# A change to a kernel

A Trainium2 kernel in raw Bass. Each change is traced through the code before it is run; then its result is given, and at the end why.

## The inputs

From the reference program:

~~~python
kernel_name = 'mk_audio_tower_d1_tok_audfeat512_r4_81dd2d'
~~~

The reference program's inputs, by name, type and shape:

~~~text
x: float32 [32, 125, 24]
L0_tok_W: float32 [128, 120]
L0_tok_b: float32 [128]
L0_tok_gamma: float32 [128]
L0_tok_beta: float32 [128]
L0_attn_Wq: float32 [128, 128]
L0_attn_bq: float32 [128]
L0_attn_Wk: float32 [128, 128]
L0_attn_bk: float32 [128]
L0_attn_Wv: float32 [128, 128]
L0_attn_bv: float32 [128]
L0_attn_Wo: float32 [128, 128]
L0_attn_bo: float32 [128]
L0_ffn_gate_w: float32 [16, 128]
L0_ffn_re_w1: float32 [16, 128, 512]
L0_ffn_re_b1: float32 [16, 512]
L0_ffn_re_w2: float32 [16, 512, 128]
L0_ffn_re_b2: float32 [16, 128]
L0_ffn_se_w1: float32 [2, 128, 512]
L0_ffn_se_b1: float32 [2, 512]
L0_ffn_se_w2: float32 [2, 512, 128]
L0_ffn_se_b2: float32 [2, 128]
~~~

## The kernel

This version passes the check below. Parts that the changes do not touch are left out, as marked.

~~~python
from contextlib import ExitStack
import concourse.bass as bass
from concourse import mybir
P = 128
F32 = mybir.dt.float32
ALU = mybir.AluOpType
ACT = mybir.ActivationFunctionType
AX = mybir.AxisListType
COLUMNS = [("tok_b", 1), ("tok_gamma", 1), ("tok_beta", 1), ("bk", 1), ("bq", 2),
           ("parity", 2), ("b1", 8), ("bv", 1)]
WIDE = [("wk", 128), ("wq", 128), ("wv", 128), ("wo", 128), ("gate", 16), ("ident", 128), ("head_of", 8),
        ("before", 128), ("every", 128), ("before_e", 256), ("numbers", 136), ("item_no", 128),
        ("region_at", 16), ("region_0", 16)]
ROWS = [("bo", 128), ("ones", 128)]
def spans(groups):
    at, out = 0, {}
    for name, width in groups:
        out[name] = (at, at + width)
        at += width
    return out, at
def count(n, most):
    if isinstance(n, int):
        return None if n <= 0 else min(n, most)
    return n
def build(nc, xT, tok_w, columns, wide, rows, re_w1, re_w2, se_w1, se_w2, re_b2, se_b2, re_b1, spare, out):
    D, B, T = xT.shape
    CTX = tok_w.shape[0] // D
    S = T - CTX + 1
    C = tok_w.shape[1]
    H, DH = 8, 16
    HP = 2 * DH
    G = H * HP // P
    E, _, F = re_w1.shape
    SH = se_w1.shape[0]
    EX = E + SH
    FB = F // P
    K = 4
    CB = 4
    NCH = B // CB
    QR = P // CB
    CW = CB * S
    N = B * S
    TS = P
    NT = (K * N + E * (TS - 1)) // TS
    WE = F + FB + FB * C
    U = 16
    R = 8
    PRE = 8
    GS = 4
    CAP = N + TS
    NULL_AT = E * CAP
    SPARE = 16
    WU = F + FB
    GATE_AT = 14
    NG = B // GS
    RANK_B = GATE_AT + GS - 6
    IN_LOOP = (B - 1 - RANK_B) // GS + 1
    LOW = S // 16 * 16
    MAGIC = 12582912.0
    BN_EPS = LN_EPS = 1e-5
    ATT_EPS = 1e-6
# ... lines 62 to 64 left out
    with ExitStack() as ctx:
        def sb(name, shape):
            return ctx.enter_context(nc.sbuf_tensor(name, shape, F32))
        def sem(name):
            return ctx.enter_context(nc.semaphore(name))
# ... lines 70 to 93 left out
        eps_col = sb("eps_col", [S, 1])
        xlnt = sb("xlnt", [P, 2, S])
        w_flat = sb("w_flat", [P, 34 * S])
        w_t = w_flat[:, 0:4 * WU].rearrange("p (n w) -> p n w", n=4)
# ... lines 98 to 101 left out
        hg_t = sb("hg_t", [P, 4, FB, TS])
        k_t = hg_t[:, :, :, :].rearrange("p n f t -> p (n f t)")[:, 0:4 * S].rearrange("p (n s) -> p n s", n=4)
        kden = sb("kden", [S, 2, H])
        krec = sb("krec", [S, 4, H])
        top_s = sb("top_s", [S, 4, H])
        q_t = sb("q_t", [P, 4, G, S])
        pad_v = sb("pad_v", [P, 4 * H * HP])
        v_pad = pad_v[0:S, :].rearrange("s (n h d) -> s n h d", n=4, h=H)
# ... lines 110 to 115 left out
        BE = B * E
# ... lines 117 to 132 left out
        place = ctx.enter_context(nc.sbuf_tensor("place", [S, B, 8], mybir.dt.uint32))
# ... lines 134 to 147 left out
        tile_step = sb("tile_step", [S, E])
        tail_at = sb("tail_at", [S, E])
        slot_f = sb("slot_f", [S, K, GS])
        slot_u = ctx.enter_context(nc.sbuf_tensor("slot_u", [S, K, B], mybir.dt.uint32))
        ids_u = ctx.enter_context(nc.sbuf_tensor("ids_u", [S, K, B], mybir.dt.uint32))
        tail_u = ctx.enter_context(nc.sbuf_tensor("tail_u", [1, E], mybir.dt.int32))
        tile_e = sb("tile_e", [1, NT])
        tile_row = sb("tile_row", [1, NT])
        tile_u = ctx.enter_context(nc.sbuf_tensor("tile_u", [1, NT], mybir.dt.int32))
        row_u = ctx.enter_context(nc.sbuf_tensor("row_u", [1, NT], mybir.dt.int32))
        b2_sb = store[:, 0:CB * C].rearrange("p (n c) -> p n c", n=CB)
        xg_ids = xg[:, :, :].bitcast(mybir.dt.uint32)
        yg = pad_v[:, 0:R * C].rearrange("p (n c) -> p n c", n=R)
        back = w_all[:, :, :].rearrange("p e w -> p (e w)")[0:S, 0:B * K * C].rearrange("s (b k c) -> s b k c", b=B, k=K)
        ordered = nc.dram_tensor("ordered", [NULL_AT + SPARE * TS, C + 1], F32, kind="Internal").ap()
        results = nc.dram_tensor("results", [K * N + 2 * SPARE * TS, C], F32, kind="Internal").ap()
        ident = wide_sb[:, wide_at["ident"][0]:wide_at["ident"][1]]
        ident_s = ident[0:S, 0:S]
        wk = wide_sb[:, wide_at["wk"][0]:wide_at["wk"][1]]
        wq = wide_sb[:, wide_at["wq"][0]:wide_at["wq"][1]]
        wv = wide_sb[:, wide_at["wv"][0]:wide_at["wv"][1]]
        wo = wide_sb[:, wide_at["wo"][0]:wide_at["wo"][1]]
        gate_w = wide_sb[:, wide_at["gate"][0]:wide_at["gate"][1]]
        head_of = wide_sb[:, wide_at["head_of"][0]:wide_at["head_of"][1]]
        before = wide_sb[0:S, wide_at["before"][0]:wide_at["before"][0] + S]
        every = wide_sb[0:S, wide_at["every"][0]:wide_at["every"][0] + S]
        before_e = wide_sb[0:S, wide_at["before_e"][0]:wide_at["before_e"][1]].rearrange("p (e f) -> p e f", e=E)
        numbers = wide_sb[:, wide_at["numbers"][0]:wide_at["numbers"][1]]
        item_no = wide_sb[0:S, wide_at["item_no"][0]:wide_at["item_no"][1]].rearrange("s (k b) -> s k b", k=K)
        region_at = wide_sb[0:S, wide_at["region_at"][0]:wide_at["region_at"][1]]
        region_0 = wide_sb[0:S, wide_at["region_0"][0]:wide_at["region_0"][1]]
        bo = rows_sb[0:1, row_at["bo"][0]:row_at["bo"][1]]
        ones = rows_sb[0:1, row_at["ones"][0]:row_at["ones"][0] + S]
        def column(name, n=0):
            at = col_at[name][0] + n
            return cols_sb[:, at:at + 1]
        ps = ctx.enter_context(nc.psum_tensor("ps", [P, 8, 512], F32))
        PT0, PT1, MA, MD = 4, 5, 6, 7
        V_AT, KS_AT, PR_AT, LG_AT = 0, C, 2 * C, 3 * C
        X_AT = 2 * S
        RK_AT = LG_AT + CB * E
        frames_in = [sem("frames_in0"), sem("frames_in1")]
        tokw_in = sem("tokw_in")
        params_in = sem("params_in")
        w_in = sem("w_in")
        stored = sem("stored")
        pads_zero = sem("pads_zero")
        tok_psum = sem("tok_psum")
        tok_sb = sem("tok_sb")
        tok_stats = sem("tok_stats")
        bn_step = sem("bn_step")
        bn_var = sem("bn_var")
        bn_log = sem("bn_log")
        bn_std = sem("bn_std")
        yt_sb = sem("yt_sb")
        y_psum = sem("y_psum")
        y_sb = sem("y_sb")
        y_stats = sem("y_stats")
        var1 = sem("var1")
        exp_table = sem("exp_table")
        rstd1_ok = sem("rstd1_ok")
        ln1_log = sem("ln1_log")
        null_in = sem("null_in")
        ln_step = sem("ln_step")
        ln_sum = sem("ln_sum")
        x_ln = sem("x_ln")
        x_t_psum = sem("x_t_psum")
        x_t_sb = sem("x_t_sb")
        bias_added = sem("bias_added")
        k_psum = sem("k_psum")
        k_sb = sem("k_sb")
        v_psum = sem("v_psum")
        ks_psum = sem("ks_psum")
        ks_read = sem("ks_read")
        ks_rec = sem("ks_rec")
        v_sb = sem("v_sb")
        s_psum = sem("s_psum")
        s_max = [sem("s_max0"), sem("s_max1")]
        s_top = [sem("s_top0"), sem("s_top1")]
        s_exp = [sem("s_exp0"), sem("s_exp1")]
        p_t_psum = [sem("p_t_psum0"), sem("p_t_psum1")]
        p_t_sb = [sem("p_t_sb0"), sem("p_t_sb1")]
        bo_psum = sem("bo_psum")
        bo_sb = sem("bo_sb")
        pv_psum = sem("pv_psum")
        o_kept = sem("o_kept")
        o_psum = sem("o_psum")
        o_rec = sem("o_rec")
        o_sb = sem("o_sb")
        o_t_psum = sem("o_t_psum")
        o_t_sb = sem("o_t_sb")
        pr_psum = sem("pr_psum")
        h2_sb = sem("h2_sb")
        h2_st = sem("h2_st")
        ln2_step = sem("ln2_step")
        var2 = sem("var2")
        ln2_log = sem("ln2_log")
        rstd2_ok = sem("rstd2_ok")
        x2_sb = sem("x2_sb")
        x2t_psum = sem("x2t_psum")
        x2t_sb = sem("x2t_sb")
        lg_psum = sem("lg_psum")
        lg_sb = sem("lg_sb")
        top_sb = sem("top_sb")
        place_sb = sem("place_sb")
        expert_sb = sem("expert_sb")
        pick_sb = sem("pick_sb")
        chosen_ok = sem("chosen_ok")
        rank_in = sem("rank_in")
        before_ok = sem("before_ok")
        ranks_psum = sem("ranks_psum")
        ranked = sem("ranked")
        hits_ok = sem("hits_ok")
        slot_sb = sem("slot_sb")
# ... lines 262 to 299 left out
        def after(eng, s, n, most=B, per=1):
            n = count(n, most)
            if n is not None:
                eng.wait_ge(s, n * per if per != 1 else n)
        def slots(slot, most, least):
            for i in range(-most, B - least):
                slot(i)
        def up_bank(c, n):
            return (6, 0, 1, 2, 3, 6, 0, 1)[n] if c == 0 else (n + 2) % 4
        def lives(b):
            return not isinstance(b, int) or 0 <= b < B
        def slots_of_tiles(eng, slot):
            cuts = [U, 3 * U, 6 * U, U + (NT - 2 - U) // U * U]
            for i in range(-2, U):
                slot(i, i % U)
            for n in range(len(cuts) - 1):
                with eng.Fori(cuts[n], cuts[n + 1] - (U - 1), U) as i:
                    for u in range(U):
                        slot(i + u, u)
            for i in range(cuts[-1], NT):
                slot(i, i % U)
        def rounds(t, r, of, first):
            return 16 * (t // of + first) if isinstance(t, int) else t * (16 // of) + (16 * first - 16 // of * r)
        def has(t):
            return not isinstance(t, int) or 0 <= t < NT
        PADS = 7
# ... lines 326 to 380 left out
        W_ALL = 16 * (E // 4 * (1 + FB) + 3)
# ... lines 382 to 393 left out
            def normalise(b):
                nc.gpsimd.tensor_scalar(x2_rows[:, b, 0:C], y_all[:, b, :], mean1[:, b:b + 1], rstd1[:, b:b + 1],
                                        ALU.subtract, ALU.mult).then_inc(x_ln, 1)
            def add_bias(b):
                pool.wait_ge(x_ln, b + 1)
                nc.gpsimd.tensor_tensor(y_all[:, b, :], y_all[:, b, :], bo_all[:, :], ALU.add).then_inc(bias_added, 1)
            def write_ids(q, k):
                if k == 0:
                    pool.wait_ge(slots_ok, q + 1)
                else:
                    pool.wait_ge(sorted_in[q % 2], 16 * GS * (q // 2 * K + k))
                seqs = slice(GS * q, GS * q + GS)
                nc.gpsimd.tensor_copy(row_ids[:, seqs, C], ids_u[:, k, seqs]).then_inc(ids_set, 1)
            def scatter(q, k, u):
                b = GS * q + u
                pool.indirect_dma_start(ordered, bass.IndirectOffsetOnAxis(ap=slot_u[:, k, b:b + 1], axis=0),
                                        x2_rows[:, b, :], None).then_inc(sorted_in[q % 2], 16)
# ... lines 411 to 427 left out
            def save(t):
                pool.wait_ge(yg_sb, t + 1)
                pool.indirect_dma_start(results, bass.IndirectOffsetOnAxis(ap=xg_ids[:, t % U, C:C + 1], axis=0),
                                        yg[:, t % R, :], None).then_inc(yg_out[t % R], 16)
            for t in range(NT):
                save(t)
            for c in range(NCH):
                pool.wait_ge(back_in[c], 32)
                for b in range(c * CB, (c + 1) * CB):
                    sc = nc.gpsimd.tensor_scalar(back[:, b, 1, :], back[:, b, 1, :], gate_v[:, 1, b:b + 1], None, ALU.mult)
                sc.then_inc(scaled_pool, 1)
        @block.tensor
        def _(pe):
            pe.wait_ge(tokw_in, 32)
            windows = frames.rearrange("p (b t) -> p b t", b=B)
            def tok_chunk(c, p):
                after(pe, tok_sb, c - 1, NCH)
                nc.tensor.matmul(ps[:, p, 0:CW], tokw_sb[:, :], windows[:, c * CB:(c + 1) * CB, 0:S],
                                 start=True, stop=True).then_inc(tok_psum, 1)
            for c in range(NCH):
                if c % (NCH // 2) == 0:
                    pe.wait_ge(frames_in[c // (NCH // 2)], 16 * CTX)
                tok_chunk(c, c % 2)
            pe.wait_ge(params_in, 32)
            for c in range(NCH):
                pe.wait_ge(yt_sb, c + 1)
                after(pe, y_sb, c - 1)
                for s in range(CB):
                    mm = nc.tensor.transpose(ps[0:S, 2 + c % 2, s * C:(s + 1) * C],
                                             yt[:, c % 2, s * S:(s + 1) * S], ident)
                mm.then_inc(y_psum, 1)
            nc.tensor.matmul(ps[0:1, MD, 0:C], column("bv"), wo, start=True, stop=False)
            nc.tensor.matmul(ps[0:1, MD, 0:C], ones[0:1, 0:1], bo, start=False, stop=True).then_inc(bo_psum, 1)
            pe.wait_ge(bo_sb, 1)
            nc.tensor.matmul(ps[0:S, MD, 0:C], ones, bo_v[:, :], start=True, stop=True).then_inc(bo_psum, 1)
            pe.wait_ge(bo_sb, 2)
            def ranks(g):
                pe.wait_ge(chosen_ok, g + 1)
                pe.wait_ge(before_ok, g + 1)
                nc.tensor.matmul(ps[0:S, MD, RK_AT:RK_AT + E], before, rank[:, :, GS - 1], start=True, stop=False)
                nc.tensor.matmul(ps[0:S, MD, RK_AT:RK_AT + E], every, before_now[:, g, :], start=False,
                                 stop=True).then_inc(ranks_psum, 1)
            def ma_free(i, last, x, k):
                for s, name, n in ((x_t_sb, "x", x), (k_sb, "k", k)):
                    if name in last or not 5 <= i < B+3:
                        after(pe, s, n)
            def md_free(i, last, p, r, s, v, l):
                for s, name, n in ((h2_sb, "p", p), (ranked, "r", r), (ks_read, "s", s), (v_sb, "v", v), (lg_sb, "l", l)):
                    if name in last or not 13 <= i < B+3:
                        if name == "l":
                            after(pe, s, n // CB, NCH)
                        elif name == "r":
                            after(pe, s, (n - RANK_B + GS - 1) // GS, IN_LOOP)
                        else:
                            after(pe, s, n)
            def pt0_free(i, last, w, a, o):
                for s, name, n in ((o_kept, "w", w), (p_t_sb[0], "a", a), (o_t_sb, "o", o)):
                    if name in last or not 8 <= i < B+5:
                        after(pe, s, n)
            def pt1_free(i, last, y, n, b):
                for s, name, n in ((x2t_sb, "y", y), (o_sb, "n", n), (p_t_sb[1], "b", b)):
                    if name in last or not 13 <= i < B+5:
                        after(pe, s, n)
            def up(c, n):
                e, fb = n // FB, n % FB
                if c > 0:
                    pe.wait_ge(f1_sb, c * SH * FB + n - 3)
                elif n == 0:
                    pe.wait_ge(w_in, W_ALL)
                    pe.wait_ge(x_t_sb, B)
                    pe.wait_ge(k_sb, B)
                elif n < 5:
                    pe.wait_ge(s_exp[(n - 1) // 2], B)
                else:
                    pe.wait_ge(f1_sb, n - 4)
                nc.tensor.matmul(ps[:, up_bank(c, n), 0:CW], w1_sb[:, e, fb * P:(fb + 1) * P],
                                 xt_all[:, bass.ts(c, CB), :], start=True, stop=True).then_inc(f1_psum, 1)
            def down(c, s):
                bank = 4 + c % 2 if c else 6
                if s == 0 and c == 0:
                    pe.wait_ge(f1_sb, 6)
                if s == 0 and c > 2:
                    pe.wait_ge(shared_sb, c - 1)
                for e in range(SH):
                    if s == 0:
                        pe.wait_ge(f1_sb, c * (SH * FB) + (e + 1) * FB)
                    for fb in range(FB):
                        mm = nc.tensor.matmul(ps[0:S, bank, s * C:(s + 1) * C], act_t[:, e, fb, s * S:(s + 1) * S],
                                              w2_sb[:, e, fb, :], start=(e == 0 and fb == 0),
                                              stop=(e == SH - 1 and fb == FB - 1))
                if s == CB - 1:
                    mm.then_inc(f2_psum, 1)
            def slot(i):
                if lives(i - 4):
                    b = i - 4
                    pe.wait_ge(x_ln, b + 1)
                    ma_free(i, "k", k=i - 4, x=i - 4)
                    nc.tensor.transpose(ps[:, MA, X_AT:X_AT + S], x2_rows[:, b, 0:C], ident_s).then_inc(x_t_psum, 1)
                if lives(i - 7):
                    b = i - 7
                    pe.wait_ge(p_t_sb[0], b + 1)
                    pe.wait_ge(v_sb, b + 1)
                    pt0_free(i, "o", o=i - 7, a=i - 6, w=i - 7)
                    for n in range(4):
                        mm = nc.tensor.matmul(ps[HP * n:HP * n + HP, PT0, 0 * S:1 * S],
                                              v_pad[:, b % 4, 0 + n, :], prob_t[:, b % 2, 0, n, :],
                                              start=True, stop=True)
                if lives(i - 8):
                    b = i - 8
                    pe.wait_ge(o_t_sb, b + 1)
                    md_free(i, "l", l=i - 12, v=i - 4, s=i - 5, p=i - 8, r=i - 8)
                    if b >= RANK_B and (b - RANK_B) % GS == 0:
                        ranks((b - RANK_B) // GS)
                    nc.tensor.matmul(ps[0:S, MD, PR_AT:PR_AT + C], o_t[:, b % 2, :], wo, start=True, stop=True).then_inc(pr_psum, 1)
                if lives(i - 7):
                    b = i - 7
                    pe.wait_ge(p_t_sb[1], b + 1)
                    pt0_free(i, "o", o=i - 7, a=i - 6, w=i - 7)
                    for n in range(4):
                        mm = nc.tensor.matmul(ps[HP * n:HP * n + HP, PT0, 1 * S:2 * S],
                                              v_pad[:, b % 4, 4 + n, :], prob_t[:, b % 2, 1, n, :],
                                              start=True, stop=True)
                    mm.then_inc(pv_psum, 1)
                if i == B + 8:
                    down(0, 1)
                if i == B + 9:
                    down(0, 2)
                    pe.wait_ge(ranked, IN_LOOP + 1)
                if i == B + 10:
                    down(0, 3)
                if i == B + 11:
                    up(1, 0)
                    up(1, 1)
                if lives(i - 12):
                    b = i - 12
                    pe.wait_ge(x2_sb, b + 1)
                    pt1_free(i, "b", b=i - 6, n=i - 7, y=i - 12)
                    nc.tensor.transpose(ps[:, PT1, 0:S], x2_rows[:, b, 0:C], ident_s).then_inc(x2t_psum, 1)
                if lives(i - 5):
                    b = i - 5
                    pe.wait_ge(k_sb, b + 1)
                    md_free(i, "pr", p=i - 7, r=i - 7, l=i - 12, v=i - 4, s=i - 5)
                    nc.tensor.matmul(ps[0:S, MD, KS_AT:KS_AT + H], k_t[:, b % 4, :], head_of, start=True, stop=True).then_inc(ks_psum, 1)
                if lives(i - 4):
                    b = i - 4
                    pe.wait_ge(x_t_sb, b + 1)
                    ma_free(i, "x", x=i - 3, k=i - 4)
                    nc.tensor.matmul(ps[:, MA, 0:S], wk, xlnt[:, b % 2, :], start=True, stop=True)
                    nc.tensor.matmul(ps[:, MA, S:2 * S], wq, xlnt[:, b % 2, :], start=True, stop=True).then_inc(k_psum, 1)
                if lives(i - 6):
                    b = i - 6
                    pe.wait_ge(s_exp[0], b + 1)
                    pt0_free(i, "w", w=i - 6, o=i - 7, a=i - 6)
                    for n in range(4):
                        mm = nc.tensor.transpose(ps[0:S, PT0, n * S:(n + 1) * S], prob[:, b % 2, 0, n, :], ident_s)
                    mm.then_inc(p_t_psum[0], 1)
                if i == B + 5:
                    up(0, 1)
                    up(0, 2)
                if lives(i - 4):
                    b = i - 4
                    pe.wait_ge(x_t_sb, b + 1)
                    md_free(i, "s", s=i - 4, p=i - 7, r=i - 7, l=i - 12, v=i - 4)
                    nc.tensor.matmul(ps[0:S, MD, V_AT:V_AT + C], xlnt[:, b % 2, :], wv, start=True, stop=True).then_inc(v_psum, 1)
                if lives(i - 7):
                    b = i - 7
                    pe.wait_ge(o_kept, b + 1)
                    pt1_free(i, "y", y=i - 11, b=i - 6, n=i - 7)
                    for g in range(G):
                        mm = nc.tensor.transpose(ps[0:S, PT1, g * P:(g + 1) * P], o_pad[:, b % 2, g, :], ident)
                    mm.then_inc(o_psum, 1)
                if i == B + 6:
                    up(0, 5)
                if lives(i - 5):
                    b = i - 5
                    pe.wait_ge(k_sb, b + 1)
                    after(pe, s_exp[0], b)
                    after(pe, s_exp[1], b)
                    for g in range(G):
                        for j in range(P // HP):
                            rows_j = slice(HP * j, HP * j + HP)
                            mm = nc.tensor.matmul(ps[0:S, j, g * S:(g + 1) * S], q_t[rows_j, b % 4, g, :], k_t[rows_j, b % 4, :],
                                                  start=True, stop=True)
                    mm.then_inc(s_psum, 1)
                if lives(i - 7):
                    b = i - 7
                    pe.wait_ge(o_sb, b + 1)
                    pt0_free(i, "a", a=i - 5, w=i - 6, o=i - 7)
                    nc.tensor.transpose(ps[:, PT0, 0:S], onorm[:, b % 2, :, :].rearrange("s h d -> s (h d)"),
                                        ident_s).then_inc(o_t_psum, 1)
                if i == B + 4:
                    up(0, 0)
                if i == B + 6:
                    up(0, 6)
                if lives(i - 6):
                    b = i - 6
                    pe.wait_ge(s_exp[1], b + 1)
                    pt1_free(i, "n", n=i - 6, y=i - 11, b=i - 6)
                    for n in range(4):
                        mm = nc.tensor.transpose(ps[0:S, PT1, n * S:(n + 1) * S], prob[:, b % 2, 1, n, :], ident_s)
                    mm.then_inc(p_t_psum[1], 1)
                if i == B + 5:
                    up(0, 3)
                    up(0, 4)
                if lives(i - 12):
                    b = i - 12
                    pe.wait_ge(x2t_sb, b + 1)
                    md_free(i, "v", v=i - 3, s=i - 4, p=i - 7, r=i - 7, l=i - 12)
                    nc.tensor.matmul(ps[0:S, MD, LG_AT + b % CB * E:LG_AT + b % CB * E + E], xt_all[:, b, :], gate_w,
                                     start=True, stop=True).then_inc(lg_psum, 1)
                if i == B + 6:
                    up(0, 7)
                if i == B + 7:
                    down(0, 0)
                if i == B + 8:
                    ranks(IN_LOOP)
            slots(slot, -4, -12)
            def totals():
                pe.wait_ge(ranked, NG)
                pe.wait_ge(before_ok, NG + 1)
                nc.tensor.matmul(ps[0:S, MD, 0:E], every, before_now[:, NG, :], start=True,
                                 stop=True).then_inc(totals_psum, 1)
            for c in range(1, PRE):
                for n in range(2 if c == 1 else 0, SH * FB):
                    up(c, n)
                    if c == 1 and n == FB - 1:
                        pe.wait_ge(lg_sb, NCH)
                        ranks(NG - 2)
                if c == 2:
# ... lines 657 to 659 left out
                if c == 1:
                    pe.wait_ge(ranked, NG - 1)
                    ranks(NG - 1)
            def slot(i, r):
                if has(i + 2):
                    t, q = i + 2, (r + 2) % U
                    pe.wait_ge(xg_in[q], rounds(t, q, U, 1))
                    if isinstance(t, int) and t == 0:
                        pe.wait_ge(ranked, NG)
                        pe.wait_ge(totals_ok, 1)
                        pe.wait_ge(shared_sb, 1)
                    after(pe, xg_sb, t - 1, NT)
                    nc.tensor.transpose(ps[:, 6 + q % 2, 0:TS], xg[:, q, 0:C], ident).then_inc(xg_psum, 1)
                if has(i + 1):
# ... lines 674 to 679 left out
                    for fb in range(FB):
                        mm = nc.tensor.matmul(ps[:, 2 + q % 2, fb * TS:(fb + 1) * TS], w_t[:, q % 4, fb * P:(fb + 1) * P],
                                              xg_t[:, q % 4, :], start=True, stop=True)
                    mm.then_inc(up_psum, 1)
                if has(i):
# ... lines 685 to 704 left out
            for c in range(NCH):
# ... lines 706 to 708 left out
                nc.tensor.matmul(sums, comb_t[:, c, :], b2_sb[:, :, :].rearrange("p n c -> p (n c)"),
                                 start=True, stop=False)
                for k in range(1, K):
                    if k == 1:
# ... lines 713 to 718 left out
        def _(act):
# ... lines 720 to 723 left out
            for c in range(NCH):
                act.wait_ge(tok_psum, c + 1)
                nc.scalar.activation(hid_t[:, c * CB:(c + 1) * CB, :].rearrange("p b s -> p (b s)"),
                                     ps[:, c % 2, 0:CW], ACT.Relu, bias=column("tok_b")).then_inc(tok_sb, 1)
            act.wait_ge(bn_var, 1)
            nc.scalar.activation(bn_t[:, 1:2], bn_t[:, 0:1], ACT.Ln).then_inc(bn_log, 1)
# ... lines 730 to 732 left out
            for c in range(NCH + 1):
                if c < NCH:
                    after(act, y_psum, c - 1)
                    nc.scalar.activation(yt[:, c % 2, :], hid_t[:, c * CB:(c + 1) * CB, :].rearrange("p b s -> p (b s)"),
                                         ACT.Identity, scale=bn_t[:, 2:3], bias=bn_t[:, 3:4]).then_inc(yt_sb, 1)
                if c > 0:
                    act.wait_ge(y_psum, c)
# ... lines 740 to 746 left out
            act.wait_ge(bo_psum, 1)
            nc.scalar.copy(bo_v[:, :], ps[0:1, MD, 0:C]).then_inc(bo_sb, 1)
            act.wait_ge(bo_psum, 2)
            nc.scalar.copy(bo_all[:, :], ps[0:S, MD, 0:C]).then_inc(bo_sb, 1)
            act.wait_ge(pads_zero, PADS)
            def gelu(c, n):
                act.wait_ge(f1_psum, c * (SH * FB) + n + 1)
                nc.scalar.activation(act_t[:, n // FB, n % FB, :], ps[:, up_bank(c, n), 0:CW], ACT.Gelu,
                                     bias=column("b1", n)).then_inc(f1_sb, 1)
            def slot(i):
                def exp(b, half):
                    act.wait_ge(s_top[half], b + 1)
                    after(act, p_t_psum[half], b - 1)
                    for n in range(4):
                        h = 4 * half + n
                        e = nc.scalar.activation(prob[:, b % 2, half, n, :],
                                                 ps[0:S, h // G, h % G * S:(h % G + 1) * S], ACT.Exp,
                                                 bias=top_s[:, b % 4, h:h + 1], scale=krec[:, b % 4, h:h + 1])
                    e.then_inc(s_exp[half], 1)
                def keep_prob_t(b, half):
                    act.wait_ge(p_t_psum[half], b + 1)
                    after(act, pv_psum, b - 1)
                    nc.scalar.copy(prob_t[:, b % 2, half, :, :].rearrange("s n t -> s (n t)"),
                                   ps[0:S, PT0 + half, 0:4 * S]).then_inc(p_t_sb[half], 1)
                if lives(i - 7):
                    b = i - 7
                    exp(b, 1)
                if lives(i - 7):
                    b = i - 7
                    keep_prob_t(b, 0)
                if lives(i - 9):
                    b = i - 9
                    if b % CB == CB - 1:
                        of = slice(b - CB + 1, b + 1)
                        act.wait_ge(var2, b // CB + 1)
                        nc.scalar.activation(rstd2[:, of], var2_all[:, of], ACT.Ln, scale=1.0 / C, bias=eps_col[:, 0:1]).then_inc(ln2_log, 1)
                        act.wait_ge(ln2_log, b // CB + 1)
                        nc.scalar.activation(rstd2[:, of], rstd2[:, of], ACT.Exp, scale=-0.5).then_inc(rstd2_ok, 1)
                if lives(i - 5):
                    b = i - 5
                    act.wait_ge(k_psum, b + 1)
                    after(act, s_psum, b - 3)
                    after(act, ks_psum, b - 3)
                    nc.scalar.activation(k_t[:, b % 4, :], ps[:, MA, 0:S], ACT.Relu, bias=column("bk"))
                    for g in range(G):
                        cp = nc.scalar.activation(q_t[:, b % 4, g, :], ps[:, MA, S:2 * S], ACT.Relu, bias=column("bq", g),
                                                  scale=column("parity", g))
                    cp.then_inc(k_sb, 1)
                if lives(i - 8):
                    b = i - 8
                    act.wait_ge(o_t_psum, b + 1)
                    after(act, pr_psum, b - 1)
                    nc.scalar.copy(o_t[:, b % 2, :], ps[:, PT0, 0:S]).then_inc(o_t_sb, 1)
                if lives(i - 7):
                    b = i - 7
                    keep_prob_t(b, 1)
                if lives(i - 4):
                    b = i - 4
                    act.wait_ge(x_t_psum, b + 1)
                    after(act, k_psum, b - 1)
                    after(act, v_psum, b - 1)
                    nc.scalar.copy(xlnt[:, b % 2, :], ps[:, MA, X_AT:X_AT + S]).then_inc(x_t_sb, 1)
                if lives(i - 6):
                    b = i - 6
                    exp(b, 0)
                if lives(i - 12):
                    b = i - 12
                    act.wait_ge(x2t_psum, b + 1)
                    nc.scalar.copy(xt_all[:, b, :], ps[:, PT1, 0:S]).then_inc(x2t_sb, 1)
                if i in (B + 6, B + 7):
                    for n in range(3) if i == B + 6 else range(3, SH * FB):
                        gelu(0, n)
            slots(slot, -4, -12)
            def gates():
                act.wait_ge(g_diff, 1)
                nc.scalar.activation(left[:, :, :], left[:, :, :], ACT.Exp).then_inc(g_exp, 1)
                nc.scalar.activation(gate_v[:, :, :], gate_v[:, :, :], ACT.Exp).then_inc(g_exp, 1)
                act.wait_ge(g_diff, 2)
                nc.scalar.activation(gate_v[:, :, :], gate_v[:, :, :], ACT.Exp).then_inc(g_exp, 1)
            for c in range(PRE):
                after(act, f2_psum, c, 10 ** 6)
                for n in range(SH * FB if c else 0):
                    gelu(c, n)
                if c == 4:
                    gates()
            def slot(i, r):
                if has(i + 1):
                    t, q = i + 1, (r + 1) % U
                    act.wait_ge(up_psum, t + 1)
                    after(act, down_psum, t - 3, NT)
                    for fb in range(FB):
                        g = nc.scalar.activation(hg_t[:, q % 4, fb, :], ps[:, 2 + q % 2, fb * TS:(fb + 1) * TS], ACT.Gelu,
                                                 bias=w_t[:, q % 4, F + fb:F + fb + 1])
                    g.then_inc(up_sb, 1)
            slots_of_tiles(act, slot)
            act.wait_ge(down_psum, NT)
            for h in range(2):
                act.wait_ge(cbt_psum, 2 * h + 2)
                nc.scalar.copy(comb_t[:, 4 * h:4 * h + 4, :].rearrange("p n s -> p (n s)"),
# ... lines 846 to 853 left out
        def _(dve):
# ... lines 855 to 864 left out
            dve.wait_ge(bn_std, 1)
            v.tensor_tensor(bn_t[:, 2:3], bn_t[:, 2:3], column("tok_gamma"), ALU.mult).then_inc(bn_step, 1)
            dve.wait_ge(bn_step, 2)
            v.scalar_tensor_tensor(bn_t[:, 3:4], bn_mv[:, 0:1], bn_t[:, 2:3], column("tok_beta"),
                                   ALU.mult, ALU.subtract).then_inc(bn_step, 1)
            dve.wait_ge(bn_step, 3)
# ... lines 871 to 894 left out
            def then(ins):
                steps[0] += 1
                ins.then_inc(gstep, 1)
                dve.wait_ge(gstep, steps[0])
            def join(c):
                of = slice(c * CB, (c + 1) * CB)
                dve.wait_ge(h2_st, (c + 1) * CB)
                v.tensor_tensor(mean2[:, of], st_all[:, of, 1], st_all[:, of, 4], ALU.add).then_inc(ln2_step, 1)
                v.tensor_tensor(half_gap[:, of], st_all[:, of, 1], st_all[:, of, 4], ALU.subtract).then_inc(ln2_step, 1)
                v.tensor_tensor(var2_all[:, of], st_all[:, of, 2], st_all[:, of, 5], ALU.add).then_inc(ln2_step, 1)
                dve.wait_ge(ln2_step, 5 * c + 3)
                v.tensor_scalar(mean2[:, of], mean2[:, of], 0.5, None, ALU.mult).then_inc(ln2_step, 1)
                v.scalar_tensor_tensor(half_gap[:, of], half_gap[:, of], 0.25 * C, half_gap[:, of],
                                       ALU.mult, ALU.mult).then_inc(ln2_step, 1)
                dve.wait_ge(ln2_step, 5 * c + 5)
                v.tensor_tensor(var2_all[:, of], var2_all[:, of], half_gap[:, of], ALU.add).then_inc(var2, 1)
            def add_before(g):
                dve.wait_ge(ranks_psum, g + 1)
                after(dve, hits_ok, g)
                v.tensor_tensor(within[:, :, :], rank[:, :, :].rearrange("s e b -> s b e"),
                                ps[0:S, MD, RK_AT:RK_AT + E].unsqueeze(1).broadcast_to([S, GS, E]),
                                ALU.add).then_inc(ranked, 1)
            def maxima(g):
                dve.wait_ge(lg_sb, g + 1)
                for b in range(GS * g, GS * g + GS):
                    v.max(out=top[:, b, :], in_=logits[:, b, :]).then_inc(top_sb, 1)
            def places(g, lo, hi):
                for b in range(GS * g + lo, GS * g + hi):
                    dve.wait_ge(top_sb, b + 1)
                    v.max_index(out=place[:, b, :], in_max=top[:, b, :], in_values=logits[:, b, :]).then_inc(place_sb, 1)
            def picks(g):
                seqs = slice(GS * g, GS * g + GS)
                dve.wait_ge(place_sb, GS * (g + 1))
                v.tensor_copy(expert_k[:, :, seqs], place[:, seqs, 0:K].rearrange("s b k -> s k b")).then_inc(expert_sb, 1)
                dve.wait_ge(expert_sb, g + 1)
                v.tensor_tensor(pick[:, :, seqs, :], expert_k[:, :, seqs].unsqueeze(3).broadcast_to([S, K, GS, E]),
                                numbers[0:S, 0:E].unsqueeze(1).unsqueeze(1).broadcast_to([S, K, GS, E]),
                                ALU.is_equal).then_inc(pick_sb, 1)
                dve.wait_ge(pick_sb, g + 1)
                after(dve, chosen_ok, g)
                v.tensor_reduce(chosen[:, :, :], pick[:, :, seqs, :].rearrange("s k b e -> s e b k"),
                                AX.X, ALU.add).then_inc(rank_in, 1)
            def count_up(g):
                dve.wait_ge(rank_in, g + 1)
                after(dve, ranks_psum, g)
                after(dve, ranked, g)
                v.tensor_tensor_scan(rank[:, :, :].rearrange("s e b -> s (e b)"),
                                     not_first[:, :, :].rearrange("s e b -> s (e b)"),
                                     chosen[:, :, :].rearrange("s e b -> s (e b)"), 0.0,
                                     ALU.mult, ALU.add).then_inc(chosen_ok, 1)
                dve.wait_ge(chosen_ok, g + 1)
                dve.wait_ge(before_ok, g + 1)
                v.tensor_tensor(before_now[:, g + 1, :], before_now[:, g, :], rank[:, :, GS - 1],
                                ALU.add).then_inc(before_ok, 1)
            def spread(g):
                dve.wait_ge(ranked, g + 1)
                after(dve, slot_sb, g)
                v.tensor_tensor(hits[:, :, :, :], pick[:, :, GS * g:GS * g + GS, :],
                                within[:, :, :].unsqueeze(1).broadcast_to([S, K, GS, E]), ALU.mult).then_inc(hits_ok, 1)
            def find_slots(g):
                dve.wait_ge(hits_ok, g + 1)
                after(dve, slots_ok, g)
                v.tensor_reduce(slot_f[:, :, :], hits[:, :, :, :], AX.X, ALU.add).then_inc(slot_sb, 1)
                dve.wait_ge(slot_sb, g + 1)
                v.tensor_copy(slot_u[:, :, GS * g:GS * g + GS], slot_f[:, :, :]).then_inc(slots_ok, 1)
            def gating(i):
                g, step = (i - GATE_AT) // GS, (i - GATE_AT) % GS
                if step == 0:
                    if 0 <= g - 1:
                        if g - 1 >= IN_LOOP:
                            add_before(g - 1)
                        spread(g - 1)
                    if 0 <= g < NG:
                        maxima(g)
                elif step == 1:
                    if 0 <= g - 1:
                        find_slots(g - 1)
                    if 0 <= g < NG:
                        places(g, 0, 3)
                elif 0 <= g < NG:
                    if step == 2:
                        places(g, 3, 4)
                        picks(g)
                    else:
                        count_up(g)
            def slot(i):
                def find_max(b, half):
                    dve.wait_ge(s_psum, b + 1)
                    after(dve, s_exp[half], b - 3)
                    v.tensor_reduce(top_s[:, b % 4, 4 * half:4 * half + 4].rearrange("s (j g) -> s j g", g=G),
                                    ps[0:S, 2 * half:2 * half + 2, 0:G * S].rearrange("s j (g t) -> s j g t", g=G),
                                    AX.X, ALU.max, negate=True).then_inc(s_max[half], 1)
                def scale_max(b, half):
                    of = slice(4 * half, 4 * half + 4)
                    dve.wait_ge(s_max[half], b + 1)
                    dve.wait_ge(ks_rec, b + 1)
                    v.tensor_tensor(top_s[:, b % 4, of], top_s[:, b % 4, of], krec[:, b % 4, of],
                                    ALU.mult).then_inc(s_top[half], 1)
# ... lines 993 to 1004 left out
                if lives(i - 11):
                    b = i - 11
                    if b % CB == CB - 1:
                        dve.wait_ge(lg_psum, b + 1)
                        v.tensor_copy(logits[:, b - CB + 1:b + 1, :].rearrange("s b e -> s (b e)"),
                                      ps[0:S, MD, LG_AT:LG_AT + CB * E]).then_inc(lg_sb, 1)
                if lives(i - 4):
                    b = i - 4
                    find_max(b, 1)
                if lives(i - 6):
                    b = i - 6
                    dve.wait_ge(pr_psum, b + 1)
                    dve.wait_ge(bias_added, b + 1)
                    v.tensor_tensor(y_all[:, b, :], ps[0:S, MD, PR_AT:PR_AT + C], y_all[:, b, :], ALU.add).then_inc(h2_sb, 1)
                    if b >= RANK_B and (b - RANK_B) % GS == 0:
                        add_before((b - RANK_B) // GS)
                if lives(i - 4):
                    b = i - 4
                    scale_max(b, 1)
                if lives(i - 6):
                    b = i - 6
                    dve.wait_ge(h2_sb, b + 1)
                    v.bn_stats(st_all[:, b, :], y_all[:, b, :]).then_inc(h2_st, 1)
                if lives(i - 5):
                    b = i - 5
                    dve.wait_ge(pv_psum, b + 1)
                    after(dve, o_psum, b - 1)
                    v.tensor_copy(o_pad[:, b % 2, :, :].rearrange("p g s -> p (g s)"), ps[:, PT0, 0:G * S]).then_inc(o_kept, 1)
                if lives(i - 6):
                    b = i - 6
                    if b % CB == CB - 1:
                        join(b // CB)
                if lives(i - 3):
                    b = i - 3
                    dve.wait_ge(ks_psum, b + 1)
                    after(dve, ks_rec, b - 1)
                    v.tensor_scalar(kden[:, b % 2, :], ps[0:S, MD, KS_AT:KS_AT + H], ATT_EPS, None, ALU.add).then_inc(ks_read, 1)
                gating(i)
                if lives(i - 2):
                    b = i - 2
                    dve.wait_ge(v_psum, b + 1)
                    after(dve, pv_psum, b - 3)
                    v.tensor_copy(v_pad[:, b % 4, :, 0:DH],
                                  ps[0:S, MD, V_AT:V_AT + C].rearrange("s (h d) -> s h d", d=DH)).then_inc(v_sb, 1)
                if lives(i - 5):
                    b = i - 5
                    dve.wait_ge(o_psum, b + 1)
                    o = ps[0:S, PT1, 0:H * HP].rearrange("s (h d) -> s h d", d=HP)
                    after(dve, o_sb, b - 1)
                    v.reciprocal(orec[:, b % 2, :], o[:, :, DH]).then_inc(o_rec, 1)
                if lives(i - 5):
                    b = i - 5
                    dve.wait_ge(o_rec, b + 1)
                    after(dve, o_t_psum, b - 1)
                    o = ps[0:S, PT1, 0:H * HP].rearrange("s (h d) -> s h d", d=HP)
                    v.tensor_tensor(onorm[:, b % 2, :, :], o[:, :, 0:DH], orec[:, b % 2, :].unsqueeze(2).broadcast_to([S, H, DH]),
                                    ALU.mult).then_inc(o_sb, 1)
                if lives(i - 3):
                    b = i - 3
                    dve.wait_ge(ks_read, b + 1)
                    after(dve, s_exp[0], b - 3)
                    after(dve, s_exp[1], b - 3)
                    v.reciprocal(krec[:, b % 4, :], kden[:, b % 2, :]).then_inc(ks_rec, 1)
            slots(slot, -2, -11)
            for i in range(B + 11, GATE_AT + GS * NG + 2):
                gating(i)
            def add_shared(c):
                dve.wait_ge(f2_psum, c + 1)
                seqs = y_all[:, c * CB:(c + 1) * CB, :].rearrange("s b c -> s (b c)")
                v.scalar_tensor_tensor(seqs, ps[0:S, 4 + c % 2 if c else 6, 0:CB * C], 1.0 / SH, seqs,
                                       ALU.mult, ALU.add).then_inc(shared_sb, 1)
            dve.wait_ge(x2_sb, B)
            dve.wait_ge(totals_psum, 1)
            v.tensor_copy(total[:, :], ps[0:S, 7, 0:E]).then_inc(total_sb, 1)
            dve.wait_ge(total_sb, 1)
            then(v.tensor_scalar(tail_at[:, :], total[:, :], 1.0, None, ALU.add))
            v.tensor_copy(tail_u[:, :], tail_at[0:1, :]).then_inc(totals_ok, 1)
            add_shared(0)
            then(v.tensor_tensor(total[:, :], total[:, :], region_at, ALU.subtract))
# ... lines 1084 to 1131 left out
            def weights(t, r):
                e = dve.value_load(tile_u[0:1, bass.ds(t, 1)], min_val=0, max_val=E - 1)
                after(dve, up_sb, t - 3, NT)
                v.tensor_copy(w_t[:, r % 4, :], w_all[:, e, 0:WU]).then_inc(w_t_sb, 1)
# ... lines 1136 to 1152 left out
            def turn_in(m):
                after(dve, cbt_psum, m, 10 ** 6)
                for p in range(2):
                    cp = v.tensor_copy(comb_b[:, p, :, 0:EX], comb[:, 8 * m + CB * p:8 * m + CB * p + CB, :])
                cp.then_inc(cb_sb, 1)
            for m in range(NCH // 2):
                turn_in(m)
# ... lines 1160 to 1169 left out
def kernel(**inputs):
# ... lines 1171 to 1175 left out
    H, DH = 8, 16
    C = a["L0_tok_W"].shape[0]
    E, _, F = a["L0_ffn_re_w1"].shape
    B, T, D = a["x"].shape
    f32 = np.float32
    def by_parity(w):
        o = np.zeros((2,) + w.shape, f32)
        for h in range(H):
            o[h % 2, ..., h * DH:(h + 1) * DH] = w[..., h * DH:(h + 1) * DH]
        return o
    S, K = T - a["L0_tok_W"].shape[1] // D + 1, 4
    NT = (K * B * S + E * (P - 1)) // P
    N, SPARES = B * S, 2 * E * P
# ... lines 1189 to 1220 left out
    args = [nc.dram_tensor(k, v.shape, mb.dt.from_np(v.dtype), kind="ExternalInput").ap() for k, v in arrays.items()]
    args.append(nc.dram_tensor("y", (B, S, C), mb.dt.float32, kind="ExternalOutput").ap())
# ... lines 1223 to 1225 left out
~~~

## The check

Each version is built for the chip and then run in the instruction-level simulator with its race detector on. The run must end, and the outputs must be finite and agree with the reference within bounds. A version can fail by a data race, a semaphore race, a deadlock, NaN or inf, wrong values, a read of memory that it has not written, or a refusal by the build. The simulator fills memory that was never written with NaN and refuses most reads of bytes that still belong to an earlier tile.

## Change 1, to the kernel above

~~~diff
--- before.py
+++ after.py
@@ -183,7 +183,8 @@
             return cols_sb[:, at:at + 1]
         ps = ctx.enter_context(nc.psum_tensor("ps", [P, 8, 512], F32))
         PT0, PT1, MA, MD = 4, 5, 6, 7
-        V_AT, KS_AT, PR_AT, LG_AT = 0, C, 2 * C, 3 * C
+        V_AT, K_AT, KS_AT = 0, C, C + S
+        PR_AT, LG_AT = C + S + 2 * H, 2 * C + S + 2 * H
         X_AT = 2 * S
         RK_AT = LG_AT + CB * E
         frames_in = [sem("frames_in0"), sem("frames_in1")]
@@ -214,9 +215,10 @@
         x_t_psum = sem("x_t_psum")
         x_t_sb = sem("x_t_sb")
         bias_added = sem("bias_added")
-        k_psum = sem("k_psum")
+        q_psum = sem("q_psum")
         k_sb = sem("k_sb")
-        v_psum = sem("v_psum")
+        q_sb = sem("q_sb")
+        kv_psum = sem("kv_psum")
         ks_psum = sem("ks_psum")
         ks_read = sem("ks_read")
         ks_rec = sem("ks_rec")
@@ -468,11 +470,11 @@
                 nc.tensor.matmul(ps[0:S, MD, RK_AT:RK_AT + E], every, before_now[:, g, :], start=False,
                                  stop=True).then_inc(ranks_psum, 1)
             def ma_free(i, last, x, k):
-                for s, name, n in ((x_t_sb, "x", x), (k_sb, "k", k)):
+                for s, name, n in ((x_t_sb, "x", x), (q_sb, "k", k)):
                     if name in last or not 5 <= i < B+3:
                         after(pe, s, n)
             def md_free(i, last, p, r, s, v, l):
-                for s, name, n in ((h2_sb, "p", p), (ranked, "r", r), (ks_read, "s", s), (v_sb, "v", v), (lg_sb, "l", l)):
+                for s, name, n in ((h2_sb, "p", p), (ranked, "r", r), (ks_read, "s", s), (v_sb, "v", v), (k_sb, "v", v), (lg_sb, "l", l)):
                     if name in last or not 13 <= i < B+3:
                         if name == "l":
                             after(pe, s, n // CB, NCH)
@@ -495,7 +497,7 @@
                 elif n == 0:
                     pe.wait_ge(w_in, W_ALL)
                     pe.wait_ge(x_t_sb, B)
-                    pe.wait_ge(k_sb, B)
+                    pe.wait_ge(q_sb, B)
                 elif n < 5:
                     pe.wait_ge(s_exp[(n - 1) // 2], B)
                 else:
@@ -572,8 +574,7 @@
                     b = i - 4
                     pe.wait_ge(x_t_sb, b + 1)
                     ma_free(i, "x", x=i - 3, k=i - 4)
-                    nc.tensor.matmul(ps[:, MA, 0:S], wk, xlnt[:, b % 2, :], start=True, stop=True)
-                    nc.tensor.matmul(ps[:, MA, S:2 * S], wq, xlnt[:, b % 2, :], start=True, stop=True).then_inc(k_psum, 1)
+                    nc.tensor.matmul(ps[:, MA, 0:S], wq, xlnt[:, b % 2, :], start=True, stop=True).then_inc(q_psum, 1)
                 if lives(i - 6):
                     b = i - 6
                     pe.wait_ge(s_exp[0], b + 1)
@@ -588,7 +589,8 @@
                     b = i - 4
                     pe.wait_ge(x_t_sb, b + 1)
                     md_free(i, "s", s=i - 4, p=i - 7, r=i - 7, l=i - 12, v=i - 4)
-                    nc.tensor.matmul(ps[0:S, MD, V_AT:V_AT + C], xlnt[:, b % 2, :], wv, start=True, stop=True).then_inc(v_psum, 1)
+                    nc.tensor.matmul(ps[:, MD, K_AT:K_AT + S], wk, xlnt[:, b % 2, :], start=True, stop=True)
+                    nc.tensor.matmul(ps[0:S, MD, V_AT:V_AT + C], xlnt[:, b % 2, :], wv, start=True, stop=True).then_inc(kv_psum, 1)
                 if lives(i - 7):
                     b = i - 7
                     pe.wait_ge(o_kept, b + 1)
@@ -601,6 +603,7 @@
                 if lives(i - 5):
                     b = i - 5
                     pe.wait_ge(k_sb, b + 1)
+                    pe.wait_ge(q_sb, b + 1)
                     after(pe, s_exp[0], b)
                     after(pe, s_exp[1], b)
                     for g in range(G):
@@ -784,14 +787,12 @@
                         nc.scalar.activation(rstd2[:, of], rstd2[:, of], ACT.Exp, scale=-0.5).then_inc(rstd2_ok, 1)
                 if lives(i - 5):
                     b = i - 5
-                    act.wait_ge(k_psum, b + 1)
+                    act.wait_ge(q_psum, b + 1)
                     after(act, s_psum, b - 3)
-                    after(act, ks_psum, b - 3)
-                    nc.scalar.activation(k_t[:, b % 4, :], ps[:, MA, 0:S], ACT.Relu, bias=column("bk"))
                     for g in range(G):
-                        cp = nc.scalar.activation(q_t[:, b % 4, g, :], ps[:, MA, S:2 * S], ACT.Relu, bias=column("bq", g),
+                        cp = nc.scalar.activation(q_t[:, b % 4, g, :], ps[:, MA, 0:S], ACT.Relu, bias=column("bq", g),
                                                   scale=column("parity", g))
-                    cp.then_inc(k_sb, 1)
+                    cp.then_inc(q_sb, 1)
                 if lives(i - 8):
                     b = i - 8
                     act.wait_ge(o_t_psum, b + 1)
@@ -803,8 +804,8 @@
                 if lives(i - 4):
                     b = i - 4
                     act.wait_ge(x_t_psum, b + 1)
-                    after(act, k_psum, b - 1)
-                    after(act, v_psum, b - 1)
+                    after(act, q_psum, b - 1)
+                    after(act, kv_psum, b - 1)
                     nc.scalar.copy(xlnt[:, b % 2, :], ps[:, MA, X_AT:X_AT + S]).then_inc(x_t_sb, 1)
                 if lives(i - 6):
                     b = i - 6
@@ -1042,7 +1043,10 @@
                 gating(i)
                 if lives(i - 2):
                     b = i - 2
-                    dve.wait_ge(v_psum, b + 1)
+                    dve.wait_ge(kv_psum, b + 1)
+                    after(dve, s_psum, b - 3)
+                    after(dve, ks_psum, b - 3)
+                    v.tensor_scalar(k_t[:, b % 4, :], ps[:, MD, K_AT:K_AT + S], column("bk"), 0.0, ALU.add, ALU.max).then_inc(k_sb, 1)
                     after(dve, pv_psum, b - 3)
                     v.tensor_copy(v_pad[:, b % 4, :, 0:DH],
                                   ps[0:S, MD, V_AT:V_AT + C].rearrange("s (h d) -> s h d", d=DH)).then_inc(v_sb, 1)
~~~

### Trace

**Step 1. The hunks.**
- Offsets: in bank MD (7), V stays at 0, K_AT = C is new, and KS, PR, LG and, through it, RK move.
- Semaphores: `k_psum` and `v_psum` go; `q_psum`, `q_sb` and `kv_psum` appear; `k_sb` stays.
- `ma_free` tests `q_sb`; `md_free` adds `(k_sb, "v", v)`.
- `up(0, 0)` waits `q_sb` at B instead of `k_sb`.
- TensorE: the Q matmul goes alone to MA columns 0:S; the K matmul moves to MD in front of V; the score block adds a `q_sb` wait.
- ScalarE: K activation and its `ks_psum` wait removed; Q reads MA 0:S and increments `q_sb`; the `xlnt` copy waits on the new names.
- VectorE: a `tensor_scalar` writes `k_t` from MD before the V copy and increments `k_sb`.

**Step 2. Does bank MD still hold everything without overlap?** C = H*DH = 128, E = 16 and CB*E = 64. `item_no` is 128 wide as (k b) with K = 4, so B = 32 and NCH = 8. V is 0:128, K is 128:128+S, KS is 128+S to 136+S with 8 spare columns, PR is 144+S to 272+S, LG is 272+S to 336+S, RK is 336+S to 352+S. S is a partition count, at most 128, so the end is at most 480 of 512 columns. Every output stays in one bank and the ranges are disjoint. MA holds Q at 0:S and X at 2S:3S, at most 384.

**Step 3. Does the K matmul's start flag damage an open group?** By the Trainium skill's PSUM page, a first matmul clears written-bits over the bank in the quadrants it writes, leaving data alone. K writes all 128 partitions. The only two-matmul group in MD inside the loop is `ranks`, whose two matmuls are adjacent on TensorE. LG blocks are single matmuls kept as data over four slots; cleared bits do not change them.

**Step 4. Is the new VectorE instruction legal?** `v.tensor_scalar(k_t[:, b % 4, :], ps[:, MD, K_AT:K_AT + S], column("bk"), 0.0, ALU.add, ALU.max)` has one PSUM tensor input, an SBUF [P, 1] scalar, an immediate and a float32 SBUF output of [128, S]. It computes max(x + bk, 0), as Relu with bias did. Is `bk` loaded on this engine's view? It lies in `cols_sb` with `tok_gamma`, which VectorE reads before the loop; the wait for it is in left-out lines, but the same columns tensor is used. Moreover, TensorE waits `tokw_in` at 32 before anything leading to `kv_psum`.

**Step 5. Who may read bank MD while TensorE writes it?** Readers inside the loop were all VectorE; K's reader is VectorE too, so only TensorE against VectorE matters. After K/V of sequence b at slot b+4, the next MD write must wait for both reads.
- Slot 4: K/V of 0. Slot 5: KS of 0 waits `k_sb` 1, and `md_free(i, "pr", ... v=i-4)` at i = 5 tests every name, so also `v_sb` 1.
- Slot 8: PR of 0 uses v = 4; K/V of 3 was written in slot 7, so count 4 covers it.
- Slot 12: LG of 0 uses v = 9; K/V of 8 was written in this slot, covered.
- Slot 20, steady: LG of 8 has "v" with v = 17, covering sequence 16 for both `k_sb` and `v_sb`. PR in slot 21 therefore follows reads of 16.
- Slot 20, KS of 15: waits `h2_sb` at 13, that is sequence 12, the PR just written; K of 15 was covered by slot 19's LG wait.
- Slots from 35 on test all names; slot 35 is K/V of 31, and slot 36 KS waits v = 32.

**Step 6. Can K/V overwrite while KS is being read?** At slot 20 the K matmul follows `md_free(i, "s", s=i - 4, ...)`, `ks_read` at 16, so KS of 15 has been read. The guard stands in front of both matmuls. On VectorE, `ks_read` of 15 is in its slot 18, after `h2_sb` of 12. A `ranks` result is read by `add_before` after that `h2_sb`; the "r" wait before KS and program order cover it.

**Step 7. Is one increment enough for two matmuls?** Only V carries `kv_psum`. The skill's TensorE page says matmuls complete in program order, so K is complete when V is. This also protects `xlnt`: ScalarE waits `q_psum` and `kv_psum` at b-1 before rewriting `xlnt[b % 2]`. For b = 2 that is count 1, sequence 0, whose Q, K and V reads are all behind it.

**Step 8. Which waits went with the removed K activation?** It waited `s_psum` b-3 and `ks_psum` b-3. For `k_t[b % 4]` at b = 4, sequence 0's score and KS matmuls must be finished: both waits at 1 now stand before the VectorE write. `q_t` is read only by scores, and ScalarE keeps `s_psum` b-3. The score block needs both operands; `k_sb` b+1 and `q_sb` b+1 are both there. KS reads only `k_t` and waits `k_sb`.

**Step 9. Bank MA.** Slot i's X transpose of i-4 waits `q_sb` at i-4, so Q of i-5 is read. Q of i-4 waits `x_t_sb` b+1, so X is read. At slot 4 count 0 means no wait, correctly. `up(0, 0)` at i = 36 overwrites bank 6 after `x_t_sb` 32 and `q_sb` 32. Nothing of K is in bank 6, so losing `k_sb` there is harmless.

**Step 10. Does moving K to VectorE close a cycle?** VectorE slot j produces `k_sb` of j-2, needing K/V from TensorE slot j+2. That matmul needs `ks_read` of j-3, earlier in VectorE slot j. TensorE slot j+3 then uses the result. With j = 18: VectorE waits K/V of 16 from TensorE slot 20; TensorE's LG in slot 20 waits K/V copied; its slot 21 waits `k_sb` 17. TensorE reaches slot 20's V after `h2_sb` 13, also earlier in VectorE slot 18. First trip: VectorE slot 2 waits `kv_psum` 1 from TensorE slot 4, which needs nothing from VectorE's loop. Its `s_psum` wait in slot 18 is 13, sequence 12, TensorE slot 17. Last trip, slot 33, takes sequence 31 from TensorE slot 35. ScalarE's Q in slot 20 needs Q from TensorE slot 19. No cycle appears.

**Step 11. Old names and aliases.** The printed code leaves no `k_psum` or `v_psum`. Some lines are left out; uses there cannot be checked. `k_t` aliases `hg_t`, written by ScalarE in the routed phase, long after the last score matmul. The semaphore count rises by one net; the total cannot be formed.

**Step 12. Weighing.** No fault was found. The riskiest new access is VectorE's read of K in MD beside TensorE's next write there; `(k_sb, "v", v)` in `md_free` together with LG's `v=i-3` closes it, and slots outside 13 to 34 test every name. The rewrite of `k_t` is closed by `after(dve, s_psum, b - 3)` and `after(dve, ks_psum, b - 3)`. The forecast is a pass, with residual risk in the unseen lines.

Verdict before the run: it passes the check (chance of passing: 88 in 100).

### Result

The version passed the check. It also gave the right result on a Trainium2 chip.

## Why change 1 passed

A near version failed with a data race:

~~~text
PsumBankConflict: PSUM bank conflict (core 0): Activation READ(ps) and the earlier DVE READ(ps) both use PSUM bank 6, partitions 0-31, and nothing orders them: the earlier instruction is DVE instruction #55 and engine Activation is only synchronized with DVE instructions through #53.
[cut]
~~~

From that version to this one (the hunks that bear on the fault; 2 others are left out):

~~~diff
--- before.py
+++ after.py
@@ -184,5 +184,6 @@
         ps = ctx.enter_context(nc.psum_tensor("ps", [P, 8, 512], F32))
         PT0, PT1, MA, MD = 4, 5, 6, 7
-        V_AT, KS_AT, PR_AT, LG_AT = 0, C, 2 * C, 3 * C
+        V_AT, K_AT, KS_AT = 0, C, C + S
+        PR_AT, LG_AT = C + S + 2 * H, 2 * C + S + 2 * H
         X_AT = 2 * S
         RK_AT = LG_AT + CB * E
@@ -470,9 +471,9 @@
                                  stop=True).then_inc(ranks_psum, 1)
             def ma_free(i, last, x, k):
-                for s, name, n in ((x_t_sb, "x", x), (k_sb, "k", k), (q_sb, "k", k)):
+                for s, name, n in ((x_t_sb, "x", x), (q_sb, "k", k)):
                     if name in last or not 5 <= i < B+3:
                         after(pe, s, n)
             def md_free(i, last, p, r, s, v, l):
-                for s, name, n in ((h2_sb, "p", p), (ranked, "r", r), (ks_read, "s", s), (v_sb, "v", v), (lg_sb, "l", l)):
+                for s, name, n in ((h2_sb, "p", p), (ranked, "r", r), (ks_read, "s", s), (v_sb, "v", v), (k_sb, "v", v), (lg_sb, "l", l)):
                     if name in last or not 13 <= i < B+3:
                         if name == "l":
@@ -575,6 +575,5 @@
                     pe.wait_ge(x_t_sb, b + 1)
                     ma_free(i, "x", x=i - 3, k=i - 4)
-                    nc.tensor.matmul(ps[:, MA, 0:S], wk, xlnt[:, b % 2, :], start=True, stop=True)
-                    nc.tensor.matmul(ps[:, MA, S:2 * S], wq, xlnt[:, b % 2, :], start=True, stop=True).then_inc(k_psum, 1)
+                    nc.tensor.matmul(ps[:, MA, 0:S], wq, xlnt[:, b % 2, :], start=True, stop=True).then_inc(q_psum, 1)
                 if lives(i - 6):
                     b = i - 6
@@ -591,5 +590,6 @@
                     pe.wait_ge(x_t_sb, b + 1)
                     md_free(i, "s", s=i - 4, p=i - 7, r=i - 7, l=i - 12, v=i - 4)
-                    nc.tensor.matmul(ps[0:S, MD, V_AT:V_AT + C], xlnt[:, b % 2, :], wv, start=True, stop=True).then_inc(v_psum, 1)
+                    nc.tensor.matmul(ps[:, MD, K_AT:K_AT + S], wk, xlnt[:, b % 2, :], start=True, stop=True)
+                    nc.tensor.matmul(ps[0:S, MD, V_AT:V_AT + C], xlnt[:, b % 2, :], wv, start=True, stop=True).then_inc(kv_psum, 1)
                 if lives(i - 7):
                     b = i - 7
@@ -788,8 +788,8 @@
                 if lives(i - 5):
                     b = i - 5
-                    act.wait_ge(k_psum, b + 1)
+                    act.wait_ge(q_psum, b + 1)
                     after(act, s_psum, b - 3)
                     for g in range(G):
-                        cp = nc.scalar.activation(q_t[:, b % 4, g, :], ps[:, MA, S:2 * S], ACT.Relu, bias=column("bq", g),
+                        cp = nc.scalar.activation(q_t[:, b % 4, g, :], ps[:, MA, 0:S], ACT.Relu, bias=column("bq", g),
                                                   scale=column("parity", g))
                     cp.then_inc(q_sb, 1)
@@ -805,6 +805,6 @@
                     b = i - 4
                     act.wait_ge(x_t_psum, b + 1)
-                    after(act, k_psum, b - 1)
-                    after(act, v_psum, b - 1)
+                    after(act, q_psum, b - 1)
+                    after(act, kv_psum, b - 1)
                     nc.scalar.copy(xlnt[:, b % 2, :], ps[:, MA, X_AT:X_AT + S]).then_inc(x_t_sb, 1)
                 if lives(i - 6):
@@ -1044,9 +1044,8 @@
                 if lives(i - 2):
                     b = i - 2
-                    dve.wait_ge(k_psum, b + 1)
+                    dve.wait_ge(kv_psum, b + 1)
                     after(dve, s_psum, b - 3)
                     after(dve, ks_psum, b - 3)
-                    v.tensor_scalar(k_t[:, b % 4, :], ps[:, MA, 0:S], column("bk"), 0.0, ALU.add, ALU.max).then_inc(k_sb, 1)
-                    dve.wait_ge(v_psum, b + 1)
+                    v.tensor_scalar(k_t[:, b % 4, :], ps[:, MD, K_AT:K_AT + S], column("bk"), 0.0, ALU.add, ALU.max).then_inc(k_sb, 1)
                     after(dve, pv_psum, b - 3)
                     v.tensor_copy(v_pad[:, b % 4, :, 0:DH],
~~~

The easiest place to break was the new engine split. K's read-out moves from ScalarE to VectorE while ScalarE goes on reading bank MA (6), for `q_t` and for the `xlnt` copy. The PSUM page decides the case: two engines may not access one bank and quadrant at the same time, reads against reads included.

The near version kept K in MA and read it with `v.tensor_scalar(k_t[:, b % 4, :], ps[:, MA, 0:S], ...)`. Its message names an Activation READ and an earlier DVE READ of bank 6, partitions 0-31, with nothing ordering them. The DVE side (#55) is this `k_t` read, the only VectorE read of bank 6 that the diff removes. The ScalarE side is the `q_t` activation: it and the `k_t` read both start from `k_psum` at b + 1, and it does not wait for `k_sb`. The `xlnt` copy is ordered indirectly, because the X transpose that it waits for stands behind `k_sb` in that version's `ma_free`.

Here K is written and read at `ps[:, MD, K_AT:K_AT + S]`. During the attention loop, ScalarE is then the only reader of bank 6 and VectorE the only reader of bank 7. What remains is TensorE against VectorE in bank 7. `(k_sb, "v", v)` in `md_free` with LG's `v=i-3` covers that: in slot 20 the count is 17, so K of 16 has been read before LG of 8 is written. In the kernel before the change, ScalarE read K, Q and X itself, so no second reader existed.

The trace in hindsight. Steps 5 and 9 decided it: every loop reader of MD is VectorE, and "Nothing of K is in bank 6". The trace did not spell out the ScalarE-against-VectorE read pair in MA that caught the near version, but its engine inventory excludes that pair. Step 4 leaned on a left-out wait for `cols_sb` and step 11 on unseen uses of the old names; the pass settles both, as well as the semaphore total.

To carry over. When a PSUM read-out moves to another engine, list which engines still read that bank: two readers in the same bank and quadrant need an order even at disjoint columns. If the data moves to another bank instead, add its read semaphore to that bank's reuse guard.
